# Looser window hand-off for the h sums in the convolution stage, and a reordered, deeper-prefetching ScalarE schedule in the resampling stage

A Trainium2 kernel in raw Bass, reviewed for correctness before it was run.

## The reference

~~~python
import numpy as np
import jax
import jax.numpy as jnp
def _softmax(x, axis=-1):
    return jax.nn.softmax(x, axis=axis)
def _gelu(x):
    return jax.nn.gelu(x, approximate=True)
def _silu(x):
    return jax.nn.silu(x)
def _sigmoid(x):
    return jax.nn.sigmoid(x)
def _layernorm(x, axis=-1, eps=1e-05):
    m = jnp.mean(x, axis=axis, keepdims=True)
    v = jnp.var(x, axis=axis, keepdims=True)
    return (x - m) / jnp.sqrt(v + eps)
def _scatter_add(tgt, idx, src, axis=0):
    return tgt.at[idx].add(src)
def _segment_sum(src, seg, n):
    return jax.ops.segment_sum(src, seg, n)
kernel_name = 'mk_conv_preact_d2_conv_nchw32_r2_93db34'
def setup_inputs(seed: int=0):
    np.random.seed(seed)
    _w = jnp.asarray
    def _rec_inputs():
        import jax
        import jax.numpy as jnp
        _gk = jax.random.key(seed)
        x = -7.109e-05 + 0.9999 * jax.random.normal(jax.random.fold_in(_gk, 1), (8, 32, 256, 256), jnp.float32)
        return x
    x = _rec_inputs()
    def _L0_conv_setup():
        import jax, jax.numpy as jnp
        import numpy as np
        R = 5
        ALPHA = 0.65
        NEG = -1e+30
        def _harmonic_basis(theta, K):
            feats = []
            for k in range(1, K + 1):
                m = (k + 1) // 2
                feats.append(jnp.cos(m * theta) if k % 2 == 1 else jnp.sin(m * theta))
            return jnp.stack(feats, axis=-1)
        def morphological_kernel(finsler_params, r, alpha):
            coords = jnp.arange(-r, r + 1, dtype=jnp.float32)
            yy, xx = jnp.meshgrid(coords, coords, indexing='ij')
            rho = jnp.sqrt(xx * xx + yy * yy)
            theta = jnp.arctan2(yy, xx)
            K = finsler_params.shape[-1]
            B = _harmonic_basis(theta, K)
            g = jnp.einsum('ck,ijk->cij', finsler_params, B)
            e = 2.0 * alpha / (2.0 * alpha - 1.0)
            nu = (2.0 * alpha - 1.0) * (2.0 * alpha) ** (-e)
            return nu * (rho ** e)[None, :, :] * jnp.exp(-e * g)
        def dilation(u, kernel, r):
            Bn, C, H, W = u.shape
            ks = 2 * r + 1
            pad = jnp.pad(u, ((0, 0), (0, 0), (r, r), (r, r)), constant_values=NEG)
            kflat = kernel.reshape(C, ks * ks)
            def body(acc, idx):
                di = idx // ks
                dj = idx % ks
                sl = jax.lax.dynamic_slice(pad, (0, 0, di, dj), (Bn, C, H, W))
                acc = jnp.maximum(acc, sl - kflat[:, idx][None, :, None, None])
                return (acc, None)
            acc0 = jnp.full((Bn, C, H, W), NEG, dtype=u.dtype)
            acc, _ = jax.lax.scan(body, acc0, jnp.arange(ks * ks))
            return acc
        key = jax.random.key(seed)
        k1, k2 = jax.random.split(key)
        inp = jax.random.normal(k1, (8, 32, 256, 256), dtype=jnp.float32)
        fp = jax.random.uniform(k2, (32, 6), dtype=jnp.float32, minval=-0.5, maxval=0.5)
        return {'input': inp, 'finsler_params': fp}
    _L0_conv_all = _L0_conv_setup()
    _L0_conv_in = {k: v for k, v in _L0_conv_all.items() if k in ('finsler_params',)}
    del _L0_conv_all
    def _L1_conv_setup():
        import jax, jax.numpy as jnp
        import numpy as np
        B, C, H, W, K = (16, 32, 128, 128, 3)
        OFFSET_RANGE_FACTOR = 1.0
        BN_EPS = 1e-05
        def _grid_sample_bilinear(img, grid):
            Bq, Cq, Hq, Wq = img.shape
            gx = (grid[..., 0] + 1.0) * 0.5 * (Wq - 1)
            gy = (grid[..., 1] + 1.0) * 0.5 * (Hq - 1)
            x0 = jnp.floor(gx)
            y0 = jnp.floor(gy)
            wx1 = gx - x0
            wy1 = gy - y0
            def corner(yi, xi, w):
                yc = jnp.clip(yi, 0, Hq - 1).astype(jnp.int32)
                xc = jnp.clip(xi, 0, Wq - 1).astype(jnp.int32)
                valid = (yi >= 0) & (yi <= Hq - 1) & (xi >= 0) & (xi <= Wq - 1)
                v = jax.vmap(lambda im, y, x: im[:, y, x])(img, yc, xc)
                return v * (w * valid.astype(img.dtype))[:, None, :, :]
            return corner(y0, x0, (1 - wy1) * (1 - wx1)) + corner(y0, x0 + 1, (1 - wy1) * wx1) + corner(y0 + 1, x0, wy1 * (1 - wx1)) + corner(y0 + 1, x0 + 1, wy1 * wx1)
        key = jax.random.key(seed)
        ks = jax.random.split(key, 5)
        s = lambda k, shp: jax.random.normal(k, shp, jnp.float32) * 0.1
        return dict(x=jax.random.normal(ks[0], (B, C, H, W), jnp.float32), proj_w=s(ks[1], (C, C, 1, 1)), proj_b=jnp.zeros((C,), jnp.float32), dw_w=s(ks[2], (C, 1, K, K)), dw_b=jnp.zeros((C,), jnp.float32), bn_g=jnp.ones((C,), jnp.float32), bn_b=jnp.zeros((C,), jnp.float32), off_w=s(ks[3], (2, C, 1, 1)))
    _L1_conv_all = _L1_conv_setup()
    _L1_conv_in = {k: v for k, v in _L1_conv_all.items() if k in ('proj_w', 'proj_b', 'dw_w', 'dw_b', 'bn_g', 'bn_b', 'off_w')}
    del _L1_conv_all
    return {'x': x, 'L0_conv_finsler_params': _L0_conv_in['finsler_params'], 'L1_conv_proj_w': _L1_conv_in['proj_w'], 'L1_conv_proj_b': _L1_conv_in['proj_b'], 'L1_conv_dw_w': _L1_conv_in['dw_w'], 'L1_conv_dw_b': _L1_conv_in['dw_b'], 'L1_conv_bn_g': _L1_conv_in['bn_g'], 'L1_conv_bn_b': _L1_conv_in['bn_b'], 'L1_conv_off_w': _L1_conv_in['off_w']}
def reference(x, L0_conv_finsler_params, L1_conv_proj_w, L1_conv_proj_b, L1_conv_dw_w, L1_conv_dw_b, L1_conv_bn_g, L1_conv_bn_b, L1_conv_off_w):
    import jax
    import jax.numpy as jnp
    def _L0_conv_ref(input, finsler_params):
        import jax, jax.numpy as jnp
        import numpy as np
        R = 5
        ALPHA = 0.65
        NEG = -1e+30
        def _harmonic_basis(theta, K):
            feats = []
            for k in range(1, K + 1):
                m = (k + 1) // 2
                feats.append(jnp.cos(m * theta) if k % 2 == 1 else jnp.sin(m * theta))
            return jnp.stack(feats, axis=-1)
        def morphological_kernel(finsler_params, r, alpha):
            coords = jnp.arange(-r, r + 1, dtype=jnp.float32)
            yy, xx = jnp.meshgrid(coords, coords, indexing='ij')
            rho = jnp.sqrt(xx * xx + yy * yy)
            theta = jnp.arctan2(yy, xx)
            K = finsler_params.shape[-1]
            B = _harmonic_basis(theta, K)
            g = jnp.einsum('ck,ijk->cij', finsler_params, B)
            e = 2.0 * alpha / (2.0 * alpha - 1.0)
            nu = (2.0 * alpha - 1.0) * (2.0 * alpha) ** (-e)
            return nu * (rho ** e)[None, :, :] * jnp.exp(-e * g)
        def dilation(u, kernel, r):
            Bn, C, H, W = u.shape
            ks = 2 * r + 1
            pad = jnp.pad(u, ((0, 0), (0, 0), (r, r), (r, r)), constant_values=NEG)
            kflat = kernel.reshape(C, ks * ks)
            def body(acc, idx):
                di = idx // ks
                dj = idx % ks
                sl = jax.lax.dynamic_slice(pad, (0, 0, di, dj), (Bn, C, H, W))
                acc = jnp.maximum(acc, sl - kflat[:, idx][None, :, None, None])
                return (acc, None)
            acc0 = jnp.full((Bn, C, H, W), NEG, dtype=u.dtype)
            acc, _ = jax.lax.scan(body, acc0, jnp.arange(ks * ks))
            return acc
        kernel = morphological_kernel(finsler_params, R, ALPHA)
        return dilation(input, kernel, R)
    def _L1_conv_ref(x, proj_w, proj_b, dw_w, dw_b, bn_g, bn_b, off_w):
        import jax, jax.numpy as jnp
        import numpy as np
        B, C, H, W, K = (16, 32, 128, 128, 3)
        OFFSET_RANGE_FACTOR = 1.0
        BN_EPS = 1e-05
        def _grid_sample_bilinear(img, grid):
            Bq, Cq, Hq, Wq = img.shape
            gx = (grid[..., 0] + 1.0) * 0.5 * (Wq - 1)
            gy = (grid[..., 1] + 1.0) * 0.5 * (Hq - 1)
            x0 = jnp.floor(gx)
            y0 = jnp.floor(gy)
            wx1 = gx - x0
            wy1 = gy - y0
            def corner(yi, xi, w):
                yc = jnp.clip(yi, 0, Hq - 1).astype(jnp.int32)
                xc = jnp.clip(xi, 0, Wq - 1).astype(jnp.int32)
                valid = (yi >= 0) & (yi <= Hq - 1) & (xi >= 0) & (xi <= Wq - 1)
                v = jax.vmap(lambda im, y, x: im[:, y, x])(img, yc, xc)
                return v * (w * valid.astype(img.dtype))[:, None, :, :]
            return corner(y0, x0, (1 - wy1) * (1 - wx1)) + corner(y0, x0 + 1, (1 - wy1) * wx1) + corner(y0 + 1, x0, wy1 * (1 - wx1)) + corner(y0 + 1, x0 + 1, wy1 * wx1)
        out = jnp.einsum('oi,bihw->bohw', proj_w[:, :, 0, 0], x) + proj_b[None, :, None, None]
        h = jax.lax.conv_general_dilated(out, dw_w, window_strides=(1, 1), padding=((1, 1), (1, 1)), feature_group_count=C, dimension_numbers=('NCHW', 'OIHW', 'NCHW'))
        h = h + dw_b[None, :, None, None]
        mean = h.mean(axis=(0, 2, 3))
        var = h.var(axis=(0, 2, 3))
        h = (h - mean[None, :, None, None]) * jax.lax.rsqrt(var + BN_EPS)[None, :, None, None]
        h = h * bn_g[None, :, None, None] + bn_b[None, :, None, None]
        h = jax.nn.gelu(h, approximate=False)
        offset = jnp.einsum('oc,bchw->bohw', off_w[:, :, 0, 0], h)
        Hk, Wk = (offset.shape[2], offset.shape[3])
        rng = jnp.array([1.0 / (Hk - 1.0), 1.0 / (Wk - 1.0)], jnp.float32)
        offset = jnp.tanh(offset) * rng[None, :, None, None] * OFFSET_RANGE_FACTOR
        offset = jnp.transpose(offset, (0, 2, 3, 1))
        ry = jnp.linspace(0.5, Hk - 0.5, Hk, dtype=jnp.float32) / (Hk - 1.0) * 2.0 - 1.0
        rx = jnp.linspace(0.5, Wk - 0.5, Wk, dtype=jnp.float32) / (Wk - 1.0) * 2.0 - 1.0
        ref = jnp.stack(jnp.meshgrid(ry, rx, indexing='ij'), axis=-1)
        pos = offset + ref[None]
        grid = pos[..., ::-1]
        return _grid_sample_bilinear(x, grid)
    def _gn(v, G=16, eps=1e-05):
        B_, C_, H_, W_ = v.shape
        g = v.reshape(B_, G, C_ // G, H_, W_)
        m = jnp.mean(g, axis=(2, 3, 4), keepdims=True)
        s = jnp.var(g, axis=(2, 3, 4), keepdims=True)
        return ((g - m) / jnp.sqrt(s + eps)).reshape(v.shape)
    def _ln_c(v, eps=1e-06):
        m = jnp.mean(v, axis=1, keepdims=True)
        s = jnp.var(v, axis=1, keepdims=True)
        return (v - m) / jnp.sqrt(s + eps)
    def _ln_t(v, eps=1e-05):
        m = jnp.mean(v, axis=-1, keepdims=True)
        s = jnp.var(v, axis=-1, keepdims=True)
        return (v - m) / jnp.sqrt(s + eps)
    def _to_tokens(v):
        B_, C_, H_, W_ = v.shape
        return v.reshape(B_, C_, H_ * W_).transpose(0, 2, 1)
    def _from_tokens(t, like):
        B_, C_, H_, W_ = like.shape
        return t.transpose(0, 2, 1).reshape(B_, C_, H_, W_)
    x = x + _L0_conv_ref(_gn(x), L0_conv_finsler_params)
    x = x + _L1_conv_ref(_gn(x), L1_conv_proj_w, L1_conv_proj_b, L1_conv_dw_w, L1_conv_dw_b, L1_conv_bn_g, L1_conv_bn_b, L1_conv_off_w)
    return x
_drawn_inputs = setup_inputs
def setup_inputs(seed=0):
    import zlib
    import numpy as np
    out = dict(_drawn_inputs(seed))
    spreads = {'L1_conv_proj_b': (0.0, 0.8),
     'L1_conv_dw_b': (0.0, 0.8),
     'L1_conv_bn_g': (1.0, 0.2),
     'L1_conv_bn_b': (0.0, 0.799)}
    factors = {}
    for name, (base, spread) in spreads.items():
        noise = np.random.default_rng([zlib.crc32(name.encode()), seed]).standard_normal(out[name].shape)
        drawn = base * np.exp(spread * noise) if base else spread * noise
        out[name] = jnp.asarray(drawn.astype(out[name].dtype))
    for name, factor in factors.items():
        out[name] = (out[name] * factor).astype(out[name].dtype)
    return out
~~~

## The kernel before

This version passed the check below.

Parts that the change does not touch are left out, as marked.

~~~python
from contextlib import ExitStack
import concourse.bass as bass
import numpy as np
from concourse import mybir
F32 = mybir.dt.float32
ALU = mybir.AluOpType
ACT = mybir.ActivationFunctionType
DVE_ONLY = [mybir.EngineType.DVE]
ACT_ONLY = [mybir.EngineType.Activation]
PE_ONLY = [mybir.EngineType.PE]
POOL_ONLY = [mybir.EngineType.Pool]
SP_ONLY = [mybir.EngineType.SP]
P = 128
CH = 32
IMG = P // CH
H = W = 256
GROUPS = 8 // IMG
R = 5
KS = 2 * R + 1
WR = 16
WIN = H // WR
NWIN = GROUPS * WIN
UR, UC = WR + 2 * R, W + 2 * R
CR = 8
CPW = WR // CR
HALF = CR // 2 * W
NEG = -1e30
GN_EPS = 1e-5
BN_EPS = 1e-5
ALPHA = 0.65
EXPO = 2.0 * ALPHA / (2.0 * ALPHA - 1.0)
NU = (2.0 * ALPHA - 1.0) * (2.0 * ALPHA) ** (-EXPO)
BANK = 512
TAPS_PE = 3
COL_FP, COL_PB, COL_DW, COL_DB, COL_BG, COL_BB, COL_OFF, COL_END = 0, 6, 7, 16, 17, 18, 19, 21
def passed(engine, turns):
    engine.sem_inc(turns, 1)
def dilation_plan(pool_pairs, pe_pairs):
# ... lines 39 to 64 left out
def build(nc, x, params, proj_w, basis_in, mats_in, out):
    x_pl = x.rearrange("b c h w -> (b c) (h w)")
    out_pl = out.rearrange("b c h w -> (b c) (h w)")
    x1_pl = nc.dram_tensor("x1_scratch", (GROUPS * P, H * W), F32, kind="Internal").ap()
    h_pl = nc.dram_tensor("h_scratch", (GROUPS * P, H * W), F32, kind="Internal").ap()
    with ExitStack() as ctx:
        def sb(name, shape):
            return ctx.enter_context(nc.sbuf_tensor(name, shape, F32))
# ... lines 73 to 96 left out
def stats_and_tables(nc, x_pl, params, basis_in, mats_in, mats, par, kt, nkt, gap_r, gap_l,
                     norm1, shift1, eps, small, pair_mean):
    TILE = 4096
    SLOTS = 4
    TILES = H * W // TILE
    SUB = TILE // BANK
    with ExitStack() as ctx:
        xt = ctx.enter_context(nc.sbuf_tensor("xt", [P, SLOTS, TILE], F32))
        stats = ctx.enter_context(nc.sbuf_tensor("stats", [P, GROUPS, TILES * SUB * 6], F32))
        bas = ctx.enter_context(nc.sbuf_tensor("bas", [P, 7, KS * KS], F32))
        ang = ctx.enter_context(nc.sbuf_tensor("ang", [P, KS * KS], F32))
        pstat = ctx.enter_context(nc.psum_tensor("pstat", [P, BANK], F32))
        consts_loaded = ctx.enter_context(nc.semaphore("consts_loaded"))
        tile_loaded = [ctx.enter_context(nc.semaphore(f"tile_loaded{s}")) for s in range(SLOTS)]
        tile_used = ctx.enter_context(nc.semaphore("tile_used"))
        sp_turns = ctx.enter_context(nc.semaphore("sp_turns1"))
        step = ctx.enter_context(nc.semaphore("step"))
        angle_ready = ctx.enter_context(nc.semaphore("angle_ready"))
        exp_ready = ctx.enter_context(nc.semaphore("exp_ready"))
        moments_ready = ctx.enter_context(nc.semaphore("moments_ready"))
        means_ready = ctx.enter_context(nc.semaphore("means_ready"))
        var_ready = ctx.enter_context(nc.semaphore("var_ready"))
        std_ready = ctx.enter_context(nc.semaphore("std_ready"))
# ... lines 120 to 216 left out
def dilation(nc, x_pl, x1_pl, ident, kt, nkt, gap_r, gap_l, norm1, shift1, sums1):
    NPOOL, NPE = 32, 22
    NORM_PIECES = ((0, 0, R), (1, R, R + WR // 2), (1, R + WR // 2, R + WR), (2, R + WR, UR))
    NORM_TURNS = (16, 20, 24, 28)
    DX_PIECES = ((0, 5), (5, 9), (9, 13), (13, 17), (17, 21), (21, UR))
    DX_AT = ((0, 22), (0, 26), (0, 30), (1, 4), (1, 9), (1, 14))
    NU, ND = len(NORM_PIECES), len(DX_PIECES)
    START_TURN, SUMS_TURN = 4, 9
    pairs, singles = dilation_plan(NPOOL, NPE)
    NCHUNK = NWIN * CPW
    CH_IT = 2 * CPW
# ... lines 228 to 241 left out
    NA = sum(kind != "pe" for kind, _ in order)
    NB = 2 * NPE
# ... lines 244 to 251 left out
    with ExitStack() as ctx:
        def sb(name, shape):
            return ctx.enter_context(nc.sbuf_tensor(name, shape, F32))
        def sem(name):
            return ctx.enter_context(nc.semaphore(name))
# ... lines 257 to 264 left out
        acc_a = ctx.enter_context(nc.psum_tensor("acc_a", [P, CR, W], F32))
        m_pe = [ctx.enter_context(nc.psum_tensor(f"m_pe{s}", [P, CR // 2, W], F32)) for s in range(2)]
# ... lines 267 to 286 left out
        with nc.Block() as block:
            @block.sync
            def _(sp):
                def load_window(slot, w, g, top=False, bottom=False):
                    lo, n = (R, WR + R) if top else (0, WR + R if bottom else UR)
                    first = w * (WR * W) + (0 if top else -R * W)
                    sp.dma_start(u[slot][:, lo:lo + n, R:R + W],
                                 x_pl[g * P:(g + 1) * P, bass.ds(first, n * W)]
                                 .rearrange("p (r w) -> p r w", w=W)).then_inc(win_loaded[slot], 16)
                def load_chunk(w, k, g):
                    sp.dma_start(xc[k][:].rearrange("p r w -> p (r w)"),
                                 x_pl[g * P:(g + 1) * P, bass.ds(w * (WR * W) + k * (CR * W), CR * W)]) \
                        .then_inc(xc_loaded[k], 16)
                def window(n, w, slot, g, ahead_w, ahead_g, top=False, bottom=False):
                    for k in range(CPW):
                        sp.wait_ge(chunk_done, n * CPW + (CPW + k + 1))
# ... lines 303 to 321 left out
                for g in range(GROUPS):
# ... lines 323 to 330 left out
                    window(base + WIN - 2, WIN - 2, 0, g, 0, ahead, top=True)
                    window(base + WIN - 1, WIN - 1, 1, g, 1 if g + 1 < GROUPS else None, ahead)
                for s in range(2):
                    sp.wait_ge(win_loaded[s], (NWIN // 2 + 1 - s) * 16)
# ... lines 335 to 337 left out
            def _(pool):
                def difference(n, slot, piece):
                    if piece == 0:
                        pool.wait_ge(u_ready, n * NU + NU)
                    lo, hi = DX_PIECES[piece]
                    nc.gpsimd.tensor_tensor(dx[slot][:, lo:hi, 0:UC - 1], u[slot][:, lo:hi, 1:UC],
                                            u[slot][:, lo:hi, 0:UC - 1], ALU.subtract).then_inc(dx_ready, 1)
                pool.sem_inc(m_pool_ready, NPOOL)
                pool.wait_ge(pads_set, 1)
                for piece in range(ND):
                    difference(0, 0, piece)
                with nc.Fori(0, NWIN // 2, engines=POOL_ONLY) as i:
                    for s in range(2):
                        for k in range(CPW):
                            c = i * CH_IT + (s * CPW + k)
                            for j, (di, base, outer) in enumerate(pool_pairs):
                                pool.wait_ge(r_pool_ready, at(c, NPOOL, j + 1))
                                used = a_before[j - 2] if j >= 2 else a_before[NPOOL + j - 2] - NA
                                pool.wait_ge(a_done, at(c, NA, used))
                                nc.gpsimd.tensor_tensor(
# ... lines 358 to 363 left out
            def _(pe):
                pe.sem_inc(m_pe_ready, NB)
                with nc.Fori(0, NWIN // 2, engines=PE_ONLY) as i:
                    for s in range(2):
# ... lines 368 to 383 left out
            def _(act):
                def normalise(n, slot, loads, piece):
                    if piece == 0:
                        act.wait_ge(win_loaded[slot], loads * 16)
                        passed(act, act_turns)
                    kind, lo, hi = NORM_PIECES[piece]
                    rows = u[slot][:, lo:hi, R:R + W]
                    nc.scalar.activation(rows, rows, ACT.Identity,
                                         bias=norm1[:, 1, kind, bass.ds(n, 1)],
# ... lines 393 to 397 left out
                def sums_before(c, k, shift_column):
                    act.wait_ge(chunk_done, c + CPW)
                    passed(act, act_turns)
                    shift = shift1[:, bass.ds(shift_column, 1)]
                    nc.scalar.activation(xc[1 - k][:], x1[1 - k][:], ACT.Identity, bias=shift,
                                         accum_out=sums1[:, 0, bass.ds(c, 1)]).then_inc(x1_summed, 1)
                    act.wait_ge(x1_summed, c * 2 + 1)
                    passed(act, act_turns)
                    nc.scalar.activation(xc[1 - k][:], x1[1 - k][:], ACT.Square, bias=shift,
                                         accum_out=sums1[:, 1, bass.ds(c, 1)]).then_inc(x1_summed, 1)
                act.sem_inc(r_pool_ready, NPOOL)
                act.sem_inc(r_pe_ready, NPE)
                act.wait_ge(pads_set, 1)
                for piece in range(NU):
                    normalise(0, 0, 1, piece)
                with nc.Fori(0, NWIN // 2, engines=ACT_ONLY) as i:
                    for s in range(2):
                        n = i * 2 + s
                        for k in range(CPW):
# ... lines 417 to 420 left out
                            for turn, (kind, j) in enumerate(act_order):
# ... lines 422 to 428 left out
                                if kind == "pool":
                                    di, base, outer = pool_pairs[j]
                                    dst, ready = r_pool[j % 2], r_pool_ready
                                    act.wait_ge(m_pool_ready, at(c, NPOOL, j - 1))
                                else:
                                    di, base, outer = pe_pairs[j]
                                    dst, ready = r_pe[j % 2], r_pe_ready
                                    act.wait_ge(m_pe_ready, at(c, NB, 2 * (j - 1)))
                                right = outer > base
                                lo = base if right else outer
                                gap = gap_r if right else gap_l
                                nc.scalar.activation(
                                    dst[:], dx[s][:, k * CR + di:k * CR + di + CR, lo:lo + W], ACT.Relu,
                                    bias=gap[:, col(di, base):col(di, base) + 1],
                                    scale=1.0 if right else -1.0).then_inc(ready, 1)
                                if k == 0 and turn in NORM_TURNS:
                                    normalise(n + 1, 1 - s, i + (1 + s), NORM_TURNS.index(turn))
                sums_before(NCHUNK, 0, NWIN)
            @block.vector
            def _(dve):
# ... lines 449 to 452 left out
                nc.vector.memset(x1[1][:], 0.0).then_inc(pads_set, 1)
                dve.sem_inc(a_done, NA)
                dve.sem_inc(b_done, NB)
                dve.sem_inc(joined, 1)
                dve.sem_inc(chunk_done, CPW)
                with nc.Fori(0, NWIN // 2, engines=DVE_ONLY) as i:
                    for s in range(2):
                        n = i * 2 + s
                        for k in range(CPW):
                            c = i * CH_IT + (s * CPW + k)
                            a_count = 0
                            for kind, j in order:
# ... lines 465 to 477 left out
                                if kind == "pool":
                                    dve.wait_ge(m_pool_ready, at(c, NPOOL, j + 1))
                                    di, base, outer = pool_pairs[j]
                                    src = m_pool[j % 2][:]
                                else:
                                    di, base = rest[j]
                                    src = u[s][:, k * CR + di:k * CR + di + CR, base:base + W]
# ... lines 485 to 497 left out
def convolution(nc, x1_pl, h_pl, proj_w, mats, par, shift1, sums1, eps, conv_in, h_shift, h_sums):
    HR = WR + 2
    QR = 4
    PARTS = WR // QR
    rows_of = [(0, 1)] + [(1 + q * QR, 1 + (q + 1) * QR) for q in range(PARTS)] + [(HR - 1, HR)]
    NPROJ = len(rows_of)
    with ExitStack() as ctx:
        def sb(name, shape):
            return ctx.enter_context(nc.sbuf_tensor(name, shape, F32))
        def sem(name):
            return ctx.enter_context(nc.semaphore(name))
# ... lines 509 to 525 left out
        pp = [ctx.enter_context(nc.psum_tensor(f"pp{s}", [P, QR, W], F32)) for s in range(2)]
        hp = [ctx.enter_context(nc.psum_tensor(f"hp{s}", [P, QR, W], F32)) for s in range(2)]
# ... lines 528 to 544 left out
        h_stored = [sem(f"h_stored{s}") for s in range(2)]
        act_turns, sp_turns = sem("act_turns2"), sem("sp_turns2")
        h_summed = sem("h_summed")
        obar_ready = sem("obar_ready")
        hbar_ready = sem("hbar_ready")
        CHAIN = 9 - TAPS_PE - 1
        with nc.Block() as block:
            @block.sync
            def _(sp):
                def load(w, g, slot, top=False, bottom=False):
                    lo, n = (1, HR - 1) if top else (0, HR - 1 if bottom else HR)
                    first = w * (WR * W) + (0 if top else -W)
                    sp.dma_start(xs[slot][:, lo:lo + n, :],
                                 x1_pl[g * P:(g + 1) * P, bass.ds(first, n * W)]
                                 .rearrange("p (r w) -> p r w", w=W)).then_inc(xs_loaded[slot], 16)
                def window(n, w, slot, g, ahead_w, ahead_g, top=False, bottom=False):
                    sp.wait_ge(projected, n * NPROJ + NPROJ)
                    passed(sp, sp_turns)
                    if ahead_w is not None:
                        load(ahead_w, ahead_g, slot, top, bottom)
                    sp.wait_ge(h_chain, n * (2 * CHAIN) + (4 * CHAIN + 1))
                    passed(sp, sp_turns)
                    sp.dma_start(h_pl[g * P:(g + 1) * P, bass.ds(w * (WR * W), WR * W)],
                                 h[slot][:].rearrange("p r w -> p (r w)")).then_inc(h_stored[slot], 16)
                sp.wait_ge(blocks_zero, 1)
                for b in range(IMG):
                    sp.dma_start(wbd[b * CH:(b + 1) * CH, b * CH:(b + 1) * CH], proj_w).then_inc(proj_loaded, 16)
                sp.sem_inc(h_stored[0], 16)
                sp.sem_inc(h_stored[1], 16)
                load(0, 0, 0, top=True)
                load(1, 0, 1)
                for g in range(GROUPS):
                    base = g * WIN
                    with nc.Fori(0, (WIN - 4) // 2, engines=SP_ONLY) as i:
                        for s in range(2):
                            w = i * 2 + s
                            window(w + base, w, s, g, w + 2, g)
                    ahead = g + 1 < GROUPS
                    window(base + WIN - 4, WIN - 4, 0, g, WIN - 2, g)
                    window(base + WIN - 3, WIN - 3, 1, g, WIN - 1, g, bottom=True)
                    window(base + WIN - 2, WIN - 2, 0, g, 0 if ahead else None, g + 1, top=True)
                    window(base + WIN - 1, WIN - 1, 1, g, 1 if ahead else None, g + 1)
                for s in range(2):
                    sp.wait_ge(h_stored[s], (NWIN // 2 + 1) * 16)
            @block.tensor
            def _(pe):
# ... lines 591 to 604 left out
                def project(n, s, g, e):
                    lo, hi = rows_of[e]
                    pe.wait_ge(evacuated, n * NPROJ + (NPROJ + e - 1))
                    for r in range(lo, hi, 2):
                        top = min(r + 2, hi)
                        last = nc.tensor.matmul(pp[e % 2][:, r - lo:top - lo, :], wg[:, g, :], xs[s][:, r:top, :],
                                                start=True, stop=True)
# ... lines 612 to 627 left out
                            pe.wait_ge(xs_loaded[s], i * 16 + (g * WIN // 2 + 1) * 16)
                            for e in range(4):
                                project(n, s, g, e)
                            for q in range(PARTS):
                                taps(n, s, q)
                                if 4 + q < NPROJ:
                                    project(n, s, g, 4 + q)
            @block.scalar
            def _(act):
                act.wait_ge(var_ready, 1)
                nc.scalar.activation(std[:], var[:], ACT.Sqrt, bias=eps[:, 0:1]).then_inc(std_ready, 1)
                act.sem_inc(evacuated, NPROJ)
                act.wait_ge(tables_ready, 1)
                def sums_before(n, s):
                    act.wait_ge(h_chain, n * (2 * CHAIN) + (2 * CHAIN + 1))
                    passed(act, act_turns)
                    nc.scalar.activation(waste[:], h[1 - s][:], ACT.Identity, bias=h_shift[:, 0:1],
                                         accum_out=h_sums[:, 0, bass.ds(n, 1)]).then_inc(h_summed, 1)
                    act.wait_ge(h_summed, n * 2 + 1)
                    passed(act, act_turns)
                    nc.scalar.activation(waste[:], h[1 - s][:], ACT.Square, bias=h_shift[:, 0:1],
                                         accum_out=h_sums[:, 1, bass.ds(n, 1)]).then_inc(h_summed, 1)
                with nc.Fori(0, NWIN // 2, engines=ACT_ONLY) as i:
                    for s in range(2):
                        n = i * 2 + s
                        for e, (lo, hi) in enumerate(rows_of):
                            if e == 0:
                                act.wait_ge(h_chain, n * (2 * CHAIN) + 1)
                            kind = 0 if e == 0 else 2 if e == NPROJ - 1 else 1
                            act.wait_ge(projected, n * NPROJ + (e + 1))
                            passed(act, act_turns)
                            nc.scalar.activation(o[s][:, lo:hi, 1:W + 1], pp[e % 2][:, 0:hi - lo, :], ACT.Identity,
                                                 bias=evac[:, 1, kind, bass.ds(n, 1)],
                                                 scale=evac[:, 0, kind, bass.ds(n, 1)]).then_inc(evacuated, 1)
# ... lines 662 to 664 left out
            def _(dve):
# ... lines 666 to 677 left out
                for t in range(2):
                    link(nc.vector.tensor_reduce(mom[:, t, :], view[:, t, :, :], mybir.AxisListType.X, ALU.add))
                nc.vector.tensor_scalar(mom[:], mom[:], 1.0 / (H * W), None, ALU.mult).then_inc(sums_ready, 1)
                dve.wait_ge(means_ready, 1)
                link(nc.vector.tensor_copy(gm[:].rearrange("p t g -> p (t g)"), hp[0][:, 0, 0:4]))
# ... lines 683 to 694 left out
                for g in range(GROUPS):
                    link(nc.vector.tensor_scalar(wg[:, g, :], pp[0][:, 0, 0:P], conv_in[:, g, 0:1], None, ALU.mult))
                for t in range(TAPS_PE):
                    link(nc.vector.tensor_scalar(diag[:, t, :], mats[:, 0, :], par[:, COL_DW + t:COL_DW + t + 1],
                                                 None, ALU.mult))
                dve.wait_ge(pt_ready, 2)
                link(nc.vector.tensor_scalar(cb[:], pp[1][:, 0, GROUPS:2 * GROUPS], par[:, COL_PB:COL_PB + 1],
                                             None, ALU.add))
                nc.vector.tensor_scalar(obar[:], pp[1][:, 0, 0:GROUPS], par[:, COL_PB:COL_PB + 1], None,
                                        ALU.add).then_inc(obar_ready, 1)
                link(nc.vector.tensor_reduce(wsum[:], par[:, COL_DW:COL_DW + 9], mybir.AxisListType.X, ALU.add))
# ... lines 706 to 709 left out
                for g in range(GROUPS):
                    lo, hi = g * WIN, (g + 1) * WIN
                    link(nc.vector.tensor_scalar(evac[:, 1, :, lo:hi], evac[:, 1, :, lo:hi], cb[:, g:g + 1], None,
                                                 ALU.mult))
                    for kind, w in ((0, lo), (2, hi - 1)):
                        link(nc.vector.memset(evac[:, :, kind, w:w + 1], 0.0))
                nc.vector.memset(cb[:], 0.0).then_inc(tables_ready, 1)
                dve.sem_inc(taps_used, PARTS)
                dve.sem_inc(h_chain, 2 * CHAIN + 1)
                with nc.Fori(0, NWIN // 2, engines=DVE_ONLY) as i:
                    for s in range(2):
                        n = i * 2 + s
                        dve.wait_ge(h_stored[s], i * 16 + 16)
                        dve.wait_ge(h_summed, n * 2 + 2)
                        for half in range(2):
                            for q in range(half * PARTS // 2, (half + 1) * PARTS // 2):
                                dve.wait_ge(taps_ready, n * PARTS + (q + 1))
                                ty, tx = divmod(TAPS_PE, 3)
                                nc.vector.scalar_tensor_tensor(
                                    out=h[s][:, q * QR:(q + 1) * QR, :],
                                    in0=o[s][:, q * QR + ty:(q + 1) * QR + ty, tx:tx + W],
                                    scalar=par[:, COL_DW + TAPS_PE:COL_DW + TAPS_PE + 1],
                                    in1=hp[q % 2][:], op0=ALU.mult, op1=ALU.add).then_inc(taps_used, 1)
                            dve.wait_ge(taps_used, n * PARTS + (PARTS + (half + 1) * PARTS // 2))
                            lo = half * WR // 2
                            for t in range(TAPS_PE + 1, 9):
# ... lines 736 to 743 left out
def resample(nc, x1_pl, h_pl, out_pl, mats, par, eps, conv_in, h_shift, h_sums):
    VR = 8
    NV = H // VR
    NALL = GROUPS * NV
    PR = 4
    with ExitStack() as ctx:
        def sb(name, shape):
            return ctx.enter_context(nc.sbuf_tensor(name, shape, F32))
        def sem(name):
            return ctx.enter_context(nc.semaphore(name))
        hw = [sb(f"hw{s}", [P, VR, W]) for s in range(2)]
        xw = [sb(f"xw{s}", [P, VR + 1, W]) for s in range(2)]
        y = [sb(f"y{s}", [P, VR + 1, W + 1]) for s in range(2)]
        ge = [sb(f"ge{s}", [P, VR, W]) for s in range(2)]
        z = [sb(f"z{s}", [P, VR, W]) for s in range(2)]
        dv = [sb(f"dv{s}", [P, VR, W + 1]) for s in range(2)]
        dd = [sb(f"dd{s}", [P, VR, W]) for s in range(2)]
        dh = [sb(f"dh{s}", [P, VR, W]) for s in range(2)]
        f = sb("f", [P, PR, W])
        res = [sb(f"res{s}", [P, VR, W]) for s in range(2)]
        off = sb("off", [P, 2, P])
        tab = sb("tab", [P, 6, NALL + 1])
        mv = sb("mv3", [P, 2])
        cm = sb("cm3", [P, 2])
        bn = sb("bn3", [P, 4])
        tx = [ctx.enter_context(nc.psum_tensor(f"tx{s}", [P, PR, W], F32)) for s in range(2)]
        ty = ctx.enter_context(nc.psum_tensor("ty", [P, PR, W], F32))
        ph = ctx.enter_context(nc.psum_tensor("ph", [P, PR, W], F32))
        step = sem("step3")
        moments_ready = sem("moments_ready3")
        means_ready = sem("means_ready3")
        var_ready = sem("var_ready3")
        std_ready = sem("std_ready3")
        tables_ready = sem("tables_ready3")
        hw_loaded = [sem(f"hw_loaded{s}") for s in range(2)]
        xw_loaded = [sem(f"xw_loaded{s}") for s in range(2)]
        y_ready = sem("y_ready")
        z_ready = sem("z_ready")
        ge_ready = sem("ge_ready")
        off_x = sem("off_x")
        off_y = sem("off_y")
# ... lines 785 to 790 left out
        stored = [sem(f"stored{s}") for s in range(2)]
        act_turns, sp_turns = sem("act_turns3"), sem("sp_turns3")
        with nc.Block() as block:
            @block.sync
            def _(sp):
                def load(w, g, slot, bottom=False):
                    n = VR if bottom else VR + 1
                    sp.dma_start(xw[slot][:, 0:n, :].rearrange("p r w -> p (r w)"),
                                 x1_pl[g * P:(g + 1) * P, bass.ds(w * (VR * W), n * W)]) \
                        .then_inc(xw_loaded[slot], 16)
                    sp.dma_start(hw[slot][:].rearrange("p r w -> p (r w)"),
                                 h_pl[g * P:(g + 1) * P, bass.ds(w * (VR * W), VR * W)]) \
                        .then_inc(hw_loaded[slot], 16)
                def window(n, w, slot, g, ahead_w, ahead_g, bottom=False):
                    if ahead_w is not None:
                        sp.wait_ge(z_ready, n + 1)
                        sp.wait_ge(ge_ready, n + 1)
                        passed(sp, sp_turns)
                        load(ahead_w, ahead_g, slot, bottom)
                    sp.wait_ge(part_y, n * 2 + 5)
                    passed(sp, sp_turns)
                    sp.dma_start(out_pl[g * P:(g + 1) * P, bass.ds(w * (VR * W), VR * W)],
                                 res[slot][:].rearrange("p r w -> p (r w)")).then_inc(stored[slot], 16)
                sp.wait_ge(tables_ready, 1)
                sp.sem_inc(stored[0], 16)
                sp.sem_inc(stored[1], 16)
                load(0, 0, 0)
                load(1, 0, 1)
                for g in range(GROUPS):
                    base = g * NV
                    with nc.Fori(0, (NV - 4) // 2, engines=SP_ONLY) as i:
                        for s in range(2):
                            w = i * 2 + s
                            window(w + base, w, s, g, w + 2, g)
                    ahead = min(g + 1, GROUPS - 1)
                    window(base + NV - 4, NV - 4, 0, g, NV - 2, g)
                    window(base + NV - 3, NV - 3, 1, g, NV - 1, g, bottom=True)
                    window(base + NV - 2, NV - 2, 0, g, 0, ahead)
                    window(base + NV - 1, NV - 1, 1, g, 1 if g + 1 < GROUPS else None, ahead)
                for s in range(2):
                    sp.wait_ge(xw_loaded[s], (NALL // 2 + 1 - s) * 16)
                    sp.wait_ge(hw_loaded[s], (NALL // 2 + 1 - s) * 16)
                    sp.wait_ge(stored[s], (NALL // 2 + 1) * 16)
            @block.tensor
            def _(pe):
                pe.wait_ge(moments_ready, 1)
                nc.tensor.matmul(ph[:, 0, 0:2], mats[:, 2, :], mv[:], start=True, stop=True).then_inc(means_ready, 1)
                pe.wait_ge(tables_ready, 1)
                with nc.Fori(0, NALL // 2, engines=PE_ONLY) as i:
                    for s in range(2):
                        n = i * 2 + s
                        pe.wait_ge(ge_ready, n + 1)
                        for p in range(2):
                            pe.wait_ge(part_x, n * 2 + (p + 1))
# ... lines 845 to 856 left out
            def _(act):
                def make_y(n, s, loads):
                    act.wait_ge(xw_loaded[s], loads * 16)
                    act.wait_ge(diffs, n * 3 + 3)
                    passed(act, act_turns)
                    for k, (lo, hi) in enumerate(((0, VR), (VR, VR + 1))):
                        nc.scalar.activation(y[s][:, lo:hi, 0:W], xw[s][:, lo:hi, :], ACT.Identity,
                                             bias=tab[:, 2 * k + 1, bass.ds(n, 1)],
                                             scale=tab[:, 2 * k, bass.ds(n, 1)]).then_inc(y_ready, 1)
                def make_ge(n, s, loads):
                    act.wait_ge(hw_loaded[s], loads * 16)
                    act.wait_ge(off_y, n * 2 + 2)
                    nc.scalar.activation(ge[s][:], hw[s][:], ACT.Gelu, bias=bn[:, 3:4], scale=bn[:, 2:3]) \
                        .then_inc(ge_ready, 1)
                def make_z(n, s):
                    act.wait_ge(part_y, n * 2 + 1)
                    passed(act, act_turns)
                    nc.scalar.activation(z[s][:], xw[s][:, 0:VR, :], ACT.Identity,
                                         bias=tab[:, 5, bass.ds(n, 1)],
                                         scale=tab[:, 4, bass.ds(n, 1)]).then_inc(z_ready, 1)
                def make_tanh(n, p):
                    act.wait_ge(off_x, n * 2 + (p + 1))
                    nc.scalar.activation(tx[p][:], tx[p][:], ACT.Tanh).then_inc(tanh_x, 1)
                    act.wait_ge(off_y, n * 2 + (p + 1 + 4))
                    nc.scalar.activation(ty[:], ty[:], ACT.Tanh).then_inc(tanh_y, 1)
                act.wait_ge(var_ready, 1)
                nc.scalar.activation(bn[:, 1:2], bn[:, 0:1], ACT.Sqrt, bias=eps[:, 0:1]).then_inc(std_ready, 1)
                act.wait_ge(tables_ready, 1)
                make_y(0, 0, 1)
                make_ge(0, 0, 1)
                make_z(0, 0)
                with nc.Fori(0, NALL // 2, engines=ACT_ONLY) as i:
                    for s in range(2):
                        n = i * 2 + s
                        make_y(n + 1, 1 - s, i + (1 + s))
                        make_tanh(n, 0)
                        make_ge(n + 1, 1 - s, i + (1 + s))
                        make_tanh(n, 1)
                        make_z(n + 1, 1 - s)
            @block.gpsimd
            def _(pool):
                pool.sem_inc(diffs, 6)
                with nc.Fori(0, NALL // 2, engines=POOL_ONLY) as i:
                    for s in range(2):
                        n = i * 2 + s
                        pool.wait_ge(y_ready, n * 2 + 2)
                        pool.wait_ge(part_y, n * 2 + 1)
                        nc.gpsimd.tensor_tensor(dh[s][:], y[s][:, 0:VR, 1:W + 1], y[s][:, 0:VR, 0:W],
                                                ALU.subtract).then_inc(diffs, 1)
                        nc.gpsimd.tensor_tensor(dv[s][:], y[s][:, 1:VR + 1, :], y[s][:, 0:VR, :],
                                                ALU.subtract).then_inc(diffs, 1)
# ... lines 908 to 911 left out
            def _(dve):
# ... lines 913 to 917 left out
                for s in range(2):
                    nc.vector.memset(y[s][:], 0.0)
                    nc.vector.memset(xw[s][:], 0.0)
                link(nc.vector.memset(tab[:], 1.0))
                for t in range(2):
                    link(nc.vector.tensor_reduce(mv[:, t:t + 1], h_sums[:, t, 1:], mybir.AxisListType.X, ALU.add))
                nc.vector.tensor_scalar(mv[:], mv[:], 1.0 / (GROUPS * H * W), None, ALU.mult) \
                    .then_inc(moments_ready, 1)
                dve.wait_ge(means_ready, 1)
# ... lines 927 to 929 left out
                dve.wait_ge(std_ready, 1)
                link(nc.vector.reciprocal(bn[:, 2:3], bn[:, 1:2]))
                link(nc.vector.tensor_tensor(bn[:, 2:3], bn[:, 2:3], par[:, COL_BG:COL_BG + 1], ALU.mult))
                link(nc.vector.tensor_tensor(cm[:, 0:1], cm[:, 0:1], h_shift[:], ALU.subtract))
                link(nc.vector.tensor_tensor(cm[:, 0:1], cm[:, 0:1], par[:, COL_DB:COL_DB + 1], ALU.add))
                link(nc.vector.tensor_tensor(cm[:, 0:1], par[:, COL_DB:COL_DB + 1], cm[:, 0:1], ALU.subtract))
                link(nc.vector.scalar_tensor_tensor(out=bn[:, 3:4], in0=cm[:, 0:1], scalar=bn[:, 2:3],
                                                    in1=par[:, COL_BB:COL_BB + 1], op0=ALU.mult, op1=ALU.add))
                for t in range(2):
                    link(nc.vector.tensor_scalar(off[:, t, :], mats[:, 3, :],
                                                 par[:, COL_OFF + t:COL_OFF + t + 1], None, ALU.mult))
                for g in range(GROUPS):
                    lo, hi = g * NV, (g + 1) * NV + (g == GROUPS - 1)
                    for t in range(2):
                        for row in (t, 2 + t):
                            link(nc.vector.tensor_scalar(tab[:, row, lo:hi], tab[:, row, lo:hi],
                                                         conv_in[:, g, t:t + 1], 0.5, ALU.mult, ALU.mult))
                    link(nc.vector.tensor_scalar(tab[:, 4, lo:hi], tab[:, 4, lo:hi],
                                                 conv_in[:, g, 0:1], None, ALU.add))
                    link(nc.vector.tensor_scalar(tab[:, 5, lo:hi], tab[:, 5, lo:hi],
                                                 conv_in[:, g, 1:2], None, ALU.mult))
                    link(nc.vector.memset(tab[:, 2:4, lo + NV - 1:lo + NV], 0.0))
                dve.sem_inc(part_x, 2)
                dve.sem_inc(part_y, 3)
                dve.sem_inc(off_y, 4)
                nc.vector.memset(cm[:], 0.0).then_inc(tables_ready, 1)
                with nc.Fori(0, NALL // 2, engines=DVE_ONLY) as i:
                    for s in range(2):
                        n = i * 2 + s
                        for p in range(2):
# ... lines 960 to 962 left out
                            if p == 0:
                                dve.wait_ge(stored[s], i * 16 + 16)
                                dve.wait_ge(z_ready, n + 1)
                                dve.wait_ge(diffs, n * 3 + 9)
                            dve.wait_ge(tanh_x, part)
# ... lines 968 to 986 left out
def kernel(**inputs):
# ... lines 988 to 994 left out
    arrays = {
        "x_dram": np.ascontiguousarray(a["x"]),
        "params_dram": np.ascontiguousarray(np.tile(params, (IMG, 1))),
# ... lines 998 to 1002 left out
    args = [nc.dram_tensor(k, v.shape, F32, kind="ExternalInput").ap() for k, v in arrays.items()]
    out = nc.dram_tensor("out_dram", a["x"].shape, F32, kind="ExternalOutput").ap()
# ... lines 1005 to 1008 left out
~~~

## The change

In the convolution, the change lets VectorE start a window once the sums over the earlier contents of that `h` slot are done, instead of waiting for the sums of the window just before it. `h_summed` starts at one so that both waits keep positive thresholds. In the resampling, ScalarE makes `y` two windows ahead, splits the two tanh steps and moves `z` and `ge` between them, so that GpSimd, TensorE and VectorE wait less. The table gains a column, and the loader fetches one more dummy window so that every trip of the loop has the same shape.

~~~diff
--- before.py
+++ after.py
@@ -636,15 +636,16 @@
             def _(act):
                 act.wait_ge(var_ready, 1)
                 nc.scalar.activation(std[:], var[:], ACT.Sqrt, bias=eps[:, 0:1]).then_inc(std_ready, 1)
                 act.sem_inc(evacuated, NPROJ)
+                act.sem_inc(h_summed, 1)
                 act.wait_ge(tables_ready, 1)
                 def sums_before(n, s):
                     act.wait_ge(h_chain, n * (2 * CHAIN) + (2 * CHAIN + 1))
                     passed(act, act_turns)
                     nc.scalar.activation(waste[:], h[1 - s][:], ACT.Identity, bias=h_shift[:, 0:1],
                                          accum_out=h_sums[:, 0, bass.ds(n, 1)]).then_inc(h_summed, 1)
-                    act.wait_ge(h_summed, n * 2 + 1)
+                    act.wait_ge(h_summed, n * 2 + 2)
                     passed(act, act_turns)
                     nc.scalar.activation(waste[:], h[1 - s][:], ACT.Square, bias=h_shift[:, 0:1],
                                          accum_out=h_sums[:, 1, bass.ds(n, 1)]).then_inc(h_summed, 1)
                 with nc.Fori(0, NWIN // 2, engines=ACT_ONLY) as i:
@@ -719,9 +720,9 @@
                 with nc.Fori(0, NWIN // 2, engines=DVE_ONLY) as i:
                     for s in range(2):
                         n = i * 2 + s
                         dve.wait_ge(h_stored[s], i * 16 + 16)
-                        dve.wait_ge(h_summed, n * 2 + 2)
+                        dve.wait_ge(h_summed, n * 2 + 1)
                         for half in range(2):
                             for q in range(half * PARTS // 2, (half + 1) * PARTS // 2):
                                 dve.wait_ge(taps_ready, n * PARTS + (q + 1))
                                 ty, tx = divmod(TAPS_PE, 3)
@@ -761,9 +762,9 @@
         dh = [sb(f"dh{s}", [P, VR, W]) for s in range(2)]
         f = sb("f", [P, PR, W])
         res = [sb(f"res{s}", [P, VR, W]) for s in range(2)]
         off = sb("off", [P, 2, P])
-        tab = sb("tab", [P, 6, NALL + 1])
+        tab = sb("tab", [P, 6, NALL + 2])
         mv = sb("mv3", [P, 2])
         cm = sb("cm3", [P, 2])
         bn = sb("bn3", [P, 4])
         tx = [ctx.enter_context(nc.psum_tensor(f"tx{s}", [P, PR, W], F32)) for s in range(2)]
@@ -801,13 +802,12 @@
                     sp.dma_start(hw[slot][:].rearrange("p r w -> p (r w)"),
                                  h_pl[g * P:(g + 1) * P, bass.ds(w * (VR * W), VR * W)]) \
                         .then_inc(hw_loaded[slot], 16)
                 def window(n, w, slot, g, ahead_w, ahead_g, bottom=False):
-                    if ahead_w is not None:
-                        sp.wait_ge(z_ready, n + 1)
-                        sp.wait_ge(ge_ready, n + 1)
-                        passed(sp, sp_turns)
-                        load(ahead_w, ahead_g, slot, bottom)
+                    sp.wait_ge(z_ready, n + 1)
+                    sp.wait_ge(ge_ready, n + 1)
+                    passed(sp, sp_turns)
+                    load(ahead_w, ahead_g, slot, bottom)
                     sp.wait_ge(part_y, n * 2 + 5)
                     passed(sp, sp_turns)
                     sp.dma_start(out_pl[g * P:(g + 1) * P, bass.ds(w * (VR * W), VR * W)],
                                  res[slot][:].rearrange("p r w -> p (r w)")).then_inc(stored[slot], 16)
@@ -825,12 +825,12 @@
                     ahead = min(g + 1, GROUPS - 1)
                     window(base + NV - 4, NV - 4, 0, g, NV - 2, g)
                     window(base + NV - 3, NV - 3, 1, g, NV - 1, g, bottom=True)
                     window(base + NV - 2, NV - 2, 0, g, 0, ahead)
-                    window(base + NV - 1, NV - 1, 1, g, 1 if g + 1 < GROUPS else None, ahead)
+                    window(base + NV - 1, NV - 1, 1, g, 1, ahead)
                 for s in range(2):
-                    sp.wait_ge(xw_loaded[s], (NALL // 2 + 1 - s) * 16)
-                    sp.wait_ge(hw_loaded[s], (NALL // 2 + 1 - s) * 16)
+                    sp.wait_ge(xw_loaded[s], (NALL // 2 + 1) * 16)
+                    sp.wait_ge(hw_loaded[s], (NALL // 2 + 1) * 16)
                     sp.wait_ge(stored[s], (NALL // 2 + 1) * 16)
             @block.tensor
             def _(pe):
                 pe.wait_ge(moments_ready, 1)
@@ -873,27 +873,31 @@
                     passed(act, act_turns)
                     nc.scalar.activation(z[s][:], xw[s][:, 0:VR, :], ACT.Identity,
                                          bias=tab[:, 5, bass.ds(n, 1)],
                                          scale=tab[:, 4, bass.ds(n, 1)]).then_inc(z_ready, 1)
-                def make_tanh(n, p):
+                def make_tanh_x(n, p):
                     act.wait_ge(off_x, n * 2 + (p + 1))
                     nc.scalar.activation(tx[p][:], tx[p][:], ACT.Tanh).then_inc(tanh_x, 1)
+                def make_tanh_y(n, p):
                     act.wait_ge(off_y, n * 2 + (p + 1 + 4))
                     nc.scalar.activation(ty[:], ty[:], ACT.Tanh).then_inc(tanh_y, 1)
                 act.wait_ge(var_ready, 1)
                 nc.scalar.activation(bn[:, 1:2], bn[:, 0:1], ACT.Sqrt, bias=eps[:, 0:1]).then_inc(std_ready, 1)
                 act.wait_ge(tables_ready, 1)
                 make_y(0, 0, 1)
+                make_y(1, 1, 1)
                 make_ge(0, 0, 1)
                 make_z(0, 0)
                 with nc.Fori(0, NALL // 2, engines=ACT_ONLY) as i:
                     for s in range(2):
                         n = i * 2 + s
-                        make_y(n + 1, 1 - s, i + (1 + s))
-                        make_tanh(n, 0)
+                        make_tanh_x(n, 0)
+                        make_tanh_y(n, 0)
+                        make_tanh_x(n, 1)
+                        make_z(n + 1, 1 - s)
                         make_ge(n + 1, 1 - s, i + (1 + s))
-                        make_tanh(n, 1)
-                        make_z(n + 1, 1 - s)
+                        make_tanh_y(n, 1)
+                        make_y(n + 2, s, i + 2)
             @block.gpsimd
             def _(pool):
                 pool.sem_inc(diffs, 6)
                 with nc.Fori(0, NALL // 2, engines=POOL_ONLY) as i:
@@ -938,9 +942,9 @@
                 for t in range(2):
                     link(nc.vector.tensor_scalar(off[:, t, :], mats[:, 3, :],
                                                  par[:, COL_OFF + t:COL_OFF + t + 1], None, ALU.mult))
                 for g in range(GROUPS):
-                    lo, hi = g * NV, (g + 1) * NV + (g == GROUPS - 1)
+                    lo, hi = g * NV, (g + 1) * NV + 2 * (g == GROUPS - 1)
                     for t in range(2):
                         for row in (t, 2 + t):
                             link(nc.vector.tensor_scalar(tab[:, row, lo:hi], tab[:, row, lo:hi],
                                                          conv_in[:, g, t:t + 1], 0.5, ALU.mult, ALU.mult))
~~~

## The check

The check is the build for the chip, then a run in the instruction-level simulator with its race detector on. The run must end, and the outputs must be finite and agree with the reference within bounds. The ways it can end:

A. it passes
B. a data race: two accesses to the same memory (SBUF, PSUM or DRAM) that nothing orders, a PSUM bank conflict among them
C. a semaphore race: a wait that different increments can meet, or an increment or clear that is not ordered with a wait and can change what the wait sees
D. deadlock or hang: instructions wait on each other for ever, whether the build finds the cycle, the simulator stops, or the run times out
E. NaN or inf turns up in an output or on the way
F. wrong values: finite, but they differ from the reference by more than the check allows
G. a read of memory that was never written or still holds another tile's data, or an access out of bounds
H. the build refuses the kernel: no space, an operand or instruction that the hardware rules do not allow, or a check of the builder such as low-precision accumulation
I. the chip stops the program with an error

## The review, before the run

**Convolution, `h_summed` counts.** The semaphore starts at 1 and `sums_before(n)` adds 2. The Identity of window n brings it to 2n+2, which matches `act.wait_ge(h_summed, n * 2 + 2)`. VectorE's `n * 2 + 1` means that `sums_before(0..n-1)` are complete. `sums_before(n-1)` is the reader of the old `h[s]` (window n-2), so the write-after-read on `h` is covered. The wait is looser than before, so it adds no cycle.

**Convolution, `waste`.** Both activations of `sums_before` write all of `waste[:]`. Inside one call the wait on `h_summed` separates them; the two share no other written bytes, so that wait exists for this write-after-write. Between calls nothing on ScalarE waits for the previous Square. The old order came through VectorE: window n waited for 2n+2 (Square n), and `sums_before(n+1)` waits on `h_chain` for window n. With 2n+1 that path reaches only Square n-1.

Inside the loop another path remains. Evacuation 0 of window n+1 follows Square n on ScalarE. `project` 2 waits for that `evacuated` count, and evacuation 2 waits for `projected`. The code already relies on a later instruction's increment covering earlier ones on its engine, for example the unlinked `nc.vector.memset(y[s][:], 0.0)`.

After the loop that path is missing. The call site is among the left-out lines. Column NWIN is needed by `h_sums[:, t, 1:]`, so a tail call `sums_before(NWIN, 0)` must follow `sums_before(NWIN-1, 1)` with no evacuation between.

With NWIN = 32, Identity 32 waits only for `h_chain` of window 31. VectorE's window 31 waited for `h_summed` ≥ 63, which is Square 30. Its taps depend on evacuations issued before the sums of trip 31. So Square 31 and Identity 32 both write `waste` with no semaphore between them. In real time Square 31 is probably long finished, but nothing proves it. This place deserves the least trust. The doubt is whether the detector counts two in-order writes of one engine; the explicit wait between Identity and Square suggests that it does.

**Resampling, `y`.** `make_y(n+2)` waits for `diffs` ≥ 3n+9 = 6 + 3(n+1), so GpSimd has finished window n in that slot. The prologue's `make_y(1, 1, 1)` needs 6, which is the initial value. Safe.

**`xw` and `hw`.** `make_z(n+1)` has no load wait of its own, but `make_y(n+1)` ran a trip earlier, or in the prologue, and waited. SP reloads after `z_ready` and `ge_ready` reach n+1. `make_y(n)` precedes `make_z(n)` on ScalarE, so all readers are finished. Safe.

**`z`, `ge`, `tx`, `ty`.** `make_z(n+1)` waits for `part_y` ≥ 2n+3, so window n-1 is consumed. `make_ge(n+1)` waits for `off_y` ≥ 2n+4, also window n-1. The tanh waits are unchanged. Each PSUM tile holds two whole banks, eight in total, so the new order shares no bank.

**Deadlock.** In trip n, `tanh_y(n,1)` needs VectorE's part (n,0). That part needs `z(n)`, the differences of n and `tanh_y(n,0)`, all issued earlier. `make_y(n+2)` needs load n+2, which SP issues after window n-1 is stored. No cycle.

**Ends and shapes.** NALL = 64. The last trip uses `tab` columns 64 and 65, and `NALL + 2` gives 66 columns. `hi` reaches 66, so both are initialised. Each slot gets 1 + 32 = 33 loads, matching `make_y(65, 1, 33)`, `make_ge(64, 0, 33)` and SP's final waits. The dummy loads read windows 0 and 1 of the last group, in bounds. The table grows by 4 bytes per row.

**Numerics.** The same operations run on the same operands.

A 0.31, B 0.58, C 0.03, D 0.02, E 0.01, F 0.02, G 0.01, H 0.01, I 0.01

Forecast: B

## The result

The version failed with a data race.

~~~text
RaceCondition: Single-core race (core 0)
WRITE(waste) without proper synchronization with prior op WRITE(waste) which is Activation instruction #4105, but this WRITE is only synchronized with Activation instructions through #4104.
Prior Instruction I-7551 : ACT Activation out=[dt.float32@waste_set:[[4096, 128], [1, 4096]], dt.float32@h_sums_set:R[Activation_tmp_7549][[66, 128], [1, 1]]] in=[dt.float32@h0_set:[[4096, 128], [1, 4096]], dt.float32@h_shift_set:[[1, 128], [1, 1]], 1, 0] func=ActivationFunctionType.Square  update:S[h_summed]++1
Current Instruction I-7556 : ACT Activation out=[dt.float32@waste_set:[[4096, 128], [1, 4096]], dt.float32@h_sums_set+32:[[66, 128], [1, 1]]] in=[dt.float32@h1_set:[[4096, 128], [1, 4096]], dt.float32@h_shift_set:[[1, 128], [1, 1]], 1, 0] func=ActivationFunctionType.Identity  update:S[h_summed]++1
~~~

## The repair

A later version passed the same check. Against the failing version:

~~~diff
--- before.py
+++ after.py
@@ -635,18 +635,19 @@
             @block.scalar
             def _(act):
                 act.wait_ge(var_ready, 1)
                 nc.scalar.activation(std[:], var[:], ACT.Sqrt, bias=eps[:, 0:1]).then_inc(std_ready, 1)
                 act.sem_inc(evacuated, NPROJ)
                 act.sem_inc(h_summed, 1)
                 act.wait_ge(tables_ready, 1)
                 def sums_before(n, s):
                     act.wait_ge(h_chain, n * (2 * CHAIN) + (2 * CHAIN + 1))
+                    act.wait_ge(h_summed, n * 2 + 1)
                     passed(act, act_turns)
                     nc.scalar.activation(waste[:], h[1 - s][:], ACT.Identity, bias=h_shift[:, 0:1],
                                          accum_out=h_sums[:, 0, bass.ds(n, 1)]).then_inc(h_summed, 1)
                     act.wait_ge(h_summed, n * 2 + 2)
                     passed(act, act_turns)
                     nc.scalar.activation(waste[:], h[1 - s][:], ACT.Square, bias=h_shift[:, 0:1],
                                          accum_out=h_sums[:, 1, bass.ds(n, 1)]).then_inc(h_summed, 1)
                 with nc.Fori(0, NWIN // 2, engines=ACT_ONLY) as i:
                     for s in range(2):
~~~

## Why

**The fault.** Every activation in `sums_before` writes all of `waste[:]`. Inside one call, `act.wait_ge(h_summed, n * 2 + 2)` orders the Square after the Identity. Between calls, `sums_before` has no wait on `h_summed` that orders the next Identity after the previous Square.

In the version that passed, that order came through VectorE. `h_summed` started at 0 and `sums_before(n)` raised it to 2n+2. VectorE's `dve.wait_ge(h_summed, n * 2 + 2)` therefore put window n after Square n. The next call waits on `h_chain` for window n. The chain was Square n, then VectorE window n, then Identity n+1.

The change starts the semaphore at 1 and waits for `n * 2 + 1`. Call n now ends at 2n+3, so 2n+1 covers only Square n-1. The wait still protects the slot of `h` that VectorE overwrites, but it no longer orders one call's first write of `waste` after the last write of the call before.

**The instructions in the message.** GROUPS is 2 and WIN is 16, so NWIN is 32. The row pitch of `h_sums` is 66, which is two rows of 33 columns.

- I-7556 is an Identity that writes `h_sums_set+32` and reads `h1`. Column 32 of the first row belongs to a call with n = 32 and s = 0, after the loop.
- I-7551 is a Square that reads `h0`, so it is the s = 1 call in the loop body. The call before the tail has n = 31.

VectorE's window 31 waited for 2·31+1 = 63, which is the initial 1 plus 31 calls of two. That is Square 30. When Identity 32 sees `h_chain` for window 31, it learns nothing about Square 31.

The message says the write is synchronized through #4104, one short of the Square at #4105. This fits #4104 being Identity 31, whose completion ScalarE awaited before Square 31. The trace does not name #4104.

**Why only the tail.** No pair inside the loop was reported before this one. A path exists there: evacuation 0 of the next window follows the Square on ScalarE, `project` with e = 2 waits for its `evacuated` count, and evacuation 2 waits for `projected`. A sum issued after those evacuations inherits the order. The tail has no evacuations of its own. The lines that place the calls are left out, so this is an inference that fits the report.

**The repair.** One line removes the race: `act.wait_ge(h_summed, n * 2 + 1)` before the Identity. For n = 32 it waits for 65, which is 1 plus 64 increments, so Square 31 has completed. For any n above 0 it means Square n-1 is done. The awaited increment comes from an earlier instruction of the same engine, so the wait cannot close a cycle. It is a true completion order, not a way round the detector.

VectorE's looser wait, the initial increment and the threshold `n * 2 + 2` stay as the change made them. So do all the resampling lines: the wider `tab`, the extra dummy load and the new order of `make_y`, `make_z`, `make_ge` and the tanh steps. The later version passes with them, so they did not cause this failure and hid no later one in this check.

**Not settled.** Guarding only the tail call, or giving the tail another scratch buffer, might also suffice; neither was run.

## On a chip

Harm on a chip is doubtful: the printed lines only ever write `waste`, and the two calls put their sums in different columns of `h_sums`, so overlapping writes would spoil only bytes that no printed line reads. The page "ScalarE: Activation LUTs" says that back-to-back ACTIVATEs overlap by about 93 ns but not in which order their writes land, and the Trainium skill's "TensorE: Matmul & The Clock Gate" gives a strict FIFO queue for ScalarE, so the judgement rests mainly on the code and no chip run is shown.

## The review in hindsight

The review chose B and named the exact pair. The step that decided it was tracing what used to order `waste` once the VectorE threshold moved: "With 2n+1 that path reaches only Square n-1." It then treated the loop and the tail apart, saw that evacuations supply a second path only inside the loop, and worked the tail with numbers: "VectorE's window 31 waited for `h_summed` ≥ 63, which is Square 30."

It also inferred the tail call from `h_sums[:, t, 1:]`, although the call site is left out. The `h_sums_set+32` in the message confirms that call.

The one open point was whether the detector counts two in-order writes of the same engine. The review took the explicit wait between Identity and Square as a sign that it does, and the run bears that out. Its checks of the resampling stage agree with the repaired version, which keeps that stage unchanged and passes.

## What to carry to other kernels

When a wait is loosened, list every ordering that passed through it, not only the buffer it visibly guards. Here a VectorE wait on `h_summed` that protected `h` also ordered ScalarE's successive writes to a shared scratch tile. Check calls after the loop separately, because the paths that order neighbouring trips may be missing there. In this run the race detector asked for a synchronized order even between two overlapping writes of one engine to scratch.
